# Start-up phase reworked (row norms on the scalar engine, vector-engine ordering, PE warm-up matmuls), and the order of the last attention row's low-part splits

A Trainium2 kernel in raw Bass, reviewed for correctness before it was run.

## The reference

~~~python
import numpy as np
import jax
import jax.numpy as jnp
def _softmax(x, axis=-1):
    return jax.nn.softmax(x, axis=axis)
def _gelu(x):
    return jax.nn.gelu(x, approximate=True)
def _silu(x):
    return jax.nn.silu(x)
def _sigmoid(x):
    return jax.nn.sigmoid(x)
def _layernorm(x, axis=-1, eps=1e-05):
    m = jnp.mean(x, axis=axis, keepdims=True)
    v = jnp.var(x, axis=axis, keepdims=True)
    return (x - m) / jnp.sqrt(v + eps)
def _scatter_add(tgt, idx, src, axis=0):
    return tgt.at[idx].add(src)
def _segment_sum(src, seg, n):
    return jax.ops.segment_sum(src, seg, n)
kernel_name = 'mk_adj_resnorm_d2_adj_r2_a21315'
def setup_inputs(seed: int=0):
    np.random.seed(seed)
    _w = jnp.asarray
    def _rec_inputs():
        import jax
        import jax.numpy as jnp
        _gk = jax.random.key(seed)
        x = -0.000929 + 1 * jax.random.normal(jax.random.fold_in(_gk, 1), (4096, 128), jnp.float32)
        _a = jax.random.bernoulli(jax.random.fold_in(_gk, 2), 0.000976562, (4096, 4096))
        _af = _a.astype(jnp.float32)
        adj = _af
        return (x, adj)
    x, adj = _rec_inputs()
    def _L0_gnn_setup():
        import jax, jax.numpy as jnp
        import numpy as np
        N, D = (4096, 128)
        EDGE_PROB = 0.005
        COS_EPS = 1e-08
        key = jax.random.key(seed)
        kx, ka = jax.random.split(key)
        x = jax.random.normal(kx, (N, D), dtype=jnp.float32)
        adj = (jax.random.uniform(ka, (N, N)) < EDGE_PROB).astype(jnp.float32)
        return {'t': jnp.float32(0.0), 'x': x, 'adj': adj, 'alpha': jnp.float32(0.5), 'beta': jnp.float32(1.0)}
    _L0_gnn_all = _L0_gnn_setup()
    _L0_gnn_in = {k: v for k, v in _L0_gnn_all.items() if k in ('t', 'alpha', 'beta')}
    del _L0_gnn_all
    def _L1_gnn_setup():
        import jax, jax.numpy as jnp
        import numpy as np
        N = 8192
        IN_DIM = 128
        OUT_DIM = 128
        key = jax.random.key(seed)
        k1, k2, k3 = jax.random.split(key, 3)
        X = jax.random.normal(k1, (N, IN_DIM), dtype=jnp.float32)
        adjm = jax.random.uniform(k2, (N, N), dtype=jnp.float32)
        stdv = float(np.sqrt(2.0 / (IN_DIM + OUT_DIM)))
        weights = jax.random.uniform(k3, (IN_DIM, OUT_DIM), dtype=jnp.float32, minval=-stdv, maxval=stdv)
        return {'X': X, 'adjm': adjm, 'weights': weights}
    _L1_gnn_all = _L1_gnn_setup()
    _L1_gnn_in = {k: v for k, v in _L1_gnn_all.items() if k in ('weights',)}
    del _L1_gnn_all
    return {'x': x, 'adj': adj, 'L0_gnn_t': _L0_gnn_in['t'], 'L0_gnn_alpha': _L0_gnn_in['alpha'], 'L0_gnn_beta': _L0_gnn_in['beta'], 'L1_gnn_weights': _L1_gnn_in['weights']}
def reference(x, adj, L0_gnn_t, L0_gnn_alpha, L0_gnn_beta, L1_gnn_weights):
    import jax
    import jax.numpy as jnp
    def _L0_gnn_ref(t, x, adj, alpha, beta):
        import jax, jax.numpy as jnp
        import numpy as np
        N, D = (4096, 128)
        EDGE_PROB = 0.005
        COS_EPS = 1e-08
        deg = jnp.clip(adj.sum(axis=1), 1.0)
        dis = deg ** (-0.5)
        adj_norm = dis[:, None] * adj * dis[None, :]
        diffusion = adj_norm @ x - x
        norms = jnp.maximum(jnp.linalg.norm(x, axis=-1), COS_EPS)
        sim = x @ x.T / (norms[:, None] * norms[None, :])
        attn = jax.nn.softmax(beta * sim * adj, axis=1)
        attn = jax.lax.stop_gradient(attn)
        return diffusion + jax.nn.sigmoid(alpha) * (attn @ x - x)
    def _L1_gnn_ref(X, adjm, weights):
        import jax, jax.numpy as jnp
        import numpy as np
        N = 8192
        IN_DIM = 128
        OUT_DIM = 128
        XW = jnp.matmul(X, weights)
        Y = jnp.matmul(adjm, XW)
        return jax.nn.relu(Y)
    x = _layernorm(x + _L0_gnn_ref(L0_gnn_t, x, adj, L0_gnn_alpha, L0_gnn_beta), axis=-1)
    x = _layernorm(x + _L1_gnn_ref(x, adj, L1_gnn_weights), axis=-1)
    return x
_drawn_inputs = setup_inputs
def setup_inputs(seed=0):
    import zlib
    import numpy as np
    out = dict(_drawn_inputs(seed))
    spreads = {}
    factors = {}
    for name, (base, spread) in spreads.items():
        noise = np.random.default_rng([zlib.crc32(name.encode()), seed]).standard_normal(out[name].shape)
        drawn = base * np.exp(spread * noise) if base else spread * noise
        out[name] = jnp.asarray(drawn.astype(out[name].dtype))
    for name, factor in factors.items():
        out[name] = (out[name] * factor).astype(out[name].dtype)
    return out
~~~

## The kernel before

This version passed the check below.

~~~python
from contextlib import ExitStack
import concourse.bass as bass
from concourse import mybir
ALU = mybir.AluOpType
ACT = mybir.ActivationFunctionType
AX = mybir.AxisListType
F32 = mybir.dt.float32
F16 = mybir.dt.float16
F8 = mybir.dt.float8e4
U8 = mybir.dt.uint8
U32 = mybir.dt.uint32
I32 = mybir.dt.int32
P = 128
K = 4
BANK = 512
BYTE_ONE = 64.0
BYTE_F8 = 2.0
XN_SCALE = 64.0
E_SCALE = 4096.0
X_SCALE = 4096.0
W_SCALE = 128.0
LN_EPS = 1e-5
MIN_NORM = 1e-8
LOWEST = -3.0e38
def two_layer_gnn(nc, x, adj, alpha, beta, weights, out):
    N, D = x.shape
    R = N // P
    B = R // K
    CH = 1024
    C = N // CH
    TC = CH // P
    H = N // BANK
    TH = BANK // P
    LAG = 3
    G = 4
    assert D == P and C == 4 and H == 8 and R == 32 and B == 8
    with ExitStack() as ctx:
        def sb(name, shape, dt):
            return ctx.enter_context(nc.sbuf_tensor(name, shape, dt))
        def psum(name, shape, dt):
            return ctx.enter_context(nc.psum_tensor(name, shape, dt))
        def sem(name):
            return ctx.enter_context(nc.semaphore(name))
        adjT = sb("adjT", [P, R, B, P], U32)
        land = sb("land", [P, 2, CH], F32)
        adj_bytes = sb("adj_bytes", [P, 2, N], U8)
        x_parts = sb("x_parts", [P, R, 2 * D], F16)
        xn_parts = sb("xn_parts", [P, 2, N], F16)
        xn_signed = sb("xn_signed", [P, 2, 2, P], F16)
        scores = sb("scores", [P, N], F32)
        u = sb("u", [P, R, D], F32)
        eT_parts = sb("eT_parts", [P, 4, 2, BANK], F16)
        ident = sb("ident", [P, P], F32)
        col = sb("col", [P, 29], F32)
        norm = sb("norm", [P, R], F32)
        deg = sb("deg", [P, C, R], F32)
        dis = sb("dis", [P, R], F32)
        dis_out = sb("dis_out", [P, R], F32)
        cmax = sb("cmax", [P, H], F32)
        csum = sb("csum", [P, C], F32)
        stats = sb("stats", [P, 6], F32)
        mv = sb("mv", [P, 2, 2], F32)
        def c(n):
            return col[:, n:n + 1]
        alpha_c, beta_c, e_alpha, sigma, u_scale, abs_beta = (c(n) for n in range(6))
        neg_max, total, r_total, gain = (c(n) for n in range(6, 10))
        attn_scale, x_up, dif_scale, w_up, w_down, eps_c = (c(n) for n in range(10, 16))
        great = col[:, 16:18]
        pow2 = col[:, 18:20]
        rpow2 = col[:, 20:22]
        std = col[:, 22:24]
        sign_beta, top = c(24), c(25)
        table_loads = [c(26), c(27), c(28)]
        rstd = sb("rstd", [P, 2], F32)
        norm_r = sb("norm_r", [P, R], F32)
        ps_s = psum("ps_s", [P, 2, BANK], F32)
        ps_e = psum("ps_e", [P, 4, BANK], F32)
        ps_acc = psum("ps_acc", [P, BANK], F32)
        ps_at = psum("ps_at", [P, BANK], F32)
        x_loaded = [sem(f"x_loaded{q}") for q in range(C)]
        small_loaded = sem("small_loaded")
        eps_set = sem("eps_set")
        w_loaded = sem("w_loaded")
        land_full = [sem("land_full0"), sem("land_full1")]
        x_again = [sem(f"x_again{q}") for q in range(C)]
        ident_zero = sem("ident_zero")
        ident_done = sem("ident_done")
        squares_done = sem("squares_done")
        norms2_done = sem("norms2_done")
        root_done = sem("root_done")
        dve_step = sem("dve_step")
        rnorm_done = sem("rnorm_done")
        xn_done = [sem(f"xn_done{q}") for q in range(C)]
        hi_scaled = sem("hi_scaled")
        xnt_turned = sem("xnt_turned")
        xnt_hi = sem("xnt_hi")
        xnt_lo = sem("xnt_lo")
        sign_done = sem("sign_done")
        signed = sem("signed")
        top_done = sem("top_done")
        great_done = sem("great_done")
        great_turned = sem("great_turned")
        great_diag = sem("great_diag")
        great_spread = sem("great_spread")
        scales_done = sem("scales_done")
        alpha_exp = sem("alpha_exp")
        sigma_done = sem("sigma_done")
        x_scaled = sem("x_scaled")
        x_hi = sem("x_hi")
        x_lo = sem("x_lo")
        u_init = sem("u_init")
        cast_done = sem("cast_done")
        adj_turned = sem("adj_turned")
        adj_stored = sem("adj_stored")
        s_done = sem("s_done")
        scores_done = sem("scores_done")
        max_done = sem("max_done")
        exp_done = sem("exp_done")
        e_turned = sem("e_turned")
        e_hi = sem("e_hi")
        e_lo = sem("e_lo")
        attn_part = sem("attn_part")
        u_half = sem("u_half")
        attn_read = sem("attn_read")
        total_done = sem("total_done")
        deg_done = sem("deg_done")
        deg_root = sem("deg_root")
        dis_done = sem("dis_done")
        y_done = sem("y_done")
        y_hi = sem("y_hi")
        y_lo = sem("y_lo")
        staged = sem("staged")
        rows_done = sem("rows_done")
        sums_read = sem("sums_read")
        hi_added = sem("hi_added")
        bn_done = sem("bn_done")
        var_done = sem("var_done")
        std_done = sem("std_done")
        rstd_done = sem("rstd_done")
        x1_done = sem("x1_done")
        x1_turned = sem("x1_turned")
        x1_kept = sem("x1_kept")
        out_done = sem("out_done")
        x1t_done = sem("x1t_done")
        xw_done = sem("xw_done")
        xw_hi = sem("xw_hi")
        xw_lo = sem("xw_lo")
        relu_done = sem("relu_done")
        out_stored = sem("out_stored")
        x_v = x.rearrange("(b p k) d -> p b (k d)", p=P, k=K)
        out_v = out.rearrange("(b p k) d -> b p (k d)", p=P, k=K)
        adj_v = adj.rearrange("(b p k) j -> b k p j", p=P, k=K)
        u_b = u[:, :, :].rearrange("p (b k) d -> p b (k d)", k=K)
        x_again_at = ([land[:, q, :].rearrange("p (r d) -> p r d", d=D) for q in range(2)]
                      + [adj_bytes[:, q, :].bitcast(F32).rearrange("p (r d) -> p r d", d=D) for q in range(2)])
        y_parts = xn_parts[:, :, :].rearrange("p a (r d) -> p r a d", d=D)
        x1t = scores[:, 0:2 * P].rearrange("p (a d) -> p a d", d=P)
        x1_now = scores[:, 2 * P:6 * P].rearrange("p (a d) -> p a d", d=P)
        wts = scores[:, 6 * P:7 * P]
        summed = scores[:, 7 * P:9 * P].rearrange("p (a d) -> p a d", d=P)
        xw_ps = [ps_acc, ps_at]
        wts_early = eT_parts[:, 0, 0, 0:2 * P].bitcast(F32)
        ones2 = eT_parts[0:2, 1, 1, 0:2 * P].bitcast(F32)
        mean = [mv[:, q, 0:1] for q in range(2)]
        var = [mv[:, q, 1:2] for q in range(2)]
        words = [adj_bytes[:, q, :].bitcast(F32) for q in range(2)]
        stage = [adj_bytes[:, q, :].bitcast(U32) for q in range(2)]
        stage8 = [adj_bytes[:, q, :].bitcast(F8).rearrange("p (b i k) -> p b i k", b=B, k=K) for q in range(2)]
        adjT8 = [adjT[:, r, :, :].rearrange("p b i -> p (b i)").bitcast(F8)
                 .rearrange("p (b i k) -> p b i k", b=B, k=K) for r in range(G)]
        adjT_rows = adjT[:, :, :, :].rearrange("p r b i -> p r (b i)")
        block = ctx.enter_context(nc.Block())
        @block.sync
        def _(sp):
            sp.dma_start(u_b[:, 0:2, :], x_v[:, 0:2, :]).then_inc(x_loaded[0], 16)
            sp.dma_start(alpha_c, alpha.rearrange("(a o) -> a o", o=1).to_broadcast([P, 1])).then_inc(small_loaded, 16)
            sp.dma_start(beta_c, beta.rearrange("(a o) -> a o", o=1).to_broadcast([P, 1])).then_inc(small_loaded, 16)
            for q in range(1, C):
                sp.dma_start(u_b[:, 2 * q:2 * q + 2, :], x_v[:, 2 * q:2 * q + 2, :]).then_inc(x_loaded[q], 16)
            sp.dma_start(wts_early, weights).then_inc(w_loaded, 16)
            def land_piece(b, k, i):
                sp.dma_start(land[:, i % 2, :], adj_v[b, k, :, i * CH:(i + 1) * CH]).then_inc(land_full[i % 2], 16)
            for k in range(K):
                for i in range(C):
                    if k * C + i >= 2:
                        sp.wait_ge(cast_done, k * C + (i - 1))
                    land_piece(0, k, i)
            with sp.Fori(1, B) as b:
                for k in range(K):
                    for i in range(C):
                        sp.wait_ge(cast_done, b * (K * C) + (k * C + i - 1))
                        land_piece(b, k, i)
            for q in range(C):
                if q < 2:
                    sp.wait_ge(cast_done, C * R - 1 + q)
                else:
                    sp.wait_ge(scores_done, (R - 3 + q) * H)
                    sp.wait_ge(adj_turned, (R - 3 + q) * 2)
                sp.dma_start(x_again_at[q].rearrange("p (b k) d -> p b (k d)", b=2),
                             x_v[:, 2 * q:2 * q + 2, :]).then_inc(x_again[q], 16)
            sp.wait_ge(e_turned, R * H)
            sp.dma_start(wts, weights).then_inc(w_loaded, 16)
            with sp.Fori(0, B) as b:
                sp.wait_ge(out_done, b * K + K)
                sp.dma_start(out_v[b], u_b[:, b, :]).then_inc(out_stored, 16)
            sp.wait_ge(out_stored, 16 * B)
        @block.gpsimd
        def _(pool):
            nc.gpsimd.memset(ones2, 1.0)
            nc.gpsimd.memset(ident[:, :], 0.0).then_inc(ident_zero, 1)
            pool.wait_ge(ident_zero, 1)
            nc.gpsimd.affine_select(out=ident[:, :], in_=ident[:, :], compare_op=ALU.not_equal, fill=1.0, base=0,
                                    pattern=[[-1, P]], channel_multiplier=1).then_inc(ident_done, 1)
            def unit_rows(q):
                pool.wait_ge(rnorm_done, q + 1)
                nc.gpsimd.tensor_tensor(
                    scores[:, q * CH:(q + 1) * CH].rearrange("p (r d) -> p r d", d=D), u[:, q * TC:(q + 1) * TC, :],
                    norm_r[:, q * TC:(q + 1) * TC].unsqueeze(2).to_broadcast([P, TC, D]),
                    ALU.mult).then_inc(xn_done[q], 1)
            def sign_block(r, q, first=False):
                if not first:
                    pool.wait_ge(s_done, r * H - H)
                nc.gpsimd.tensor_tensor(xn_signed[:, q, :, :], xn_parts[:, :, bass.ds(r * P, P)],
                                        sign_beta.unsqueeze(2).to_broadcast([P, 2, P]), ALU.mult).then_inc(signed, 1)
            unit_rows(1)
            unit_rows(3)
            pool.wait_ge(sign_done, 1)
            pool.wait_ge(xnt_lo, 1)
            sign_block(0, 0, first=True)
            sign_block(1, 1, first=True)
            pool.wait_ge(scales_done, 1)
            for q in range(C):
                x_q, x_both = u[:, q * TC:(q + 1) * TC, :], x_parts[:, q * TC:(q + 1) * TC, :]
                pool.wait_ge(xn_done[q], 1)
                nc.gpsimd.tensor_scalar(x_q, x_q, x_up, 1.0, ALU.mult, ALU.mult).then_inc(x_scaled, 1)
                pool.wait_ge(x_scaled, q + 1)
                nc.gpsimd.tensor_scalar(x_both[:, :, 0:D], x_q, 1.0, 1.0, ALU.mult, ALU.mult).then_inc(x_hi, 1)
                pool.wait_ge(x_hi, q + 1)
                nc.gpsimd.tensor_tensor(x_both[:, :, D:2 * D], x_q, x_both[:, :, 0:D], ALU.subtract).then_inc(x_lo, 1)
            pool.wait_ge(sigma_done, 1)
            for q in range(C):
                pool.wait_ge(x_lo, q + 1)
                v = u[:, q * TC:(q + 1) * TC, :].rearrange("p r d -> p (r d)")
                nc.gpsimd.tensor_scalar(v, v, u_scale, 1.0, ALU.mult, ALU.mult).then_inc(u_init, 1)
            with pool.Fori(2, R - 1, 2) as r:
                sign_block(r, 0)
                sign_block(r + 1, 1)
            pool.wait_ge(dis_done, 1)
            for q in range(C):
                pool.wait_ge(x_again[q], 16)
                y_q = x_again_at[q]
                nc.gpsimd.tensor_tensor(y_q, y_q, norm_r[:, q * TC:(q + 1) * TC].unsqueeze(2).to_broadcast([P, TC, D]),
                                        ALU.mult).then_inc(y_done, 1)
                pool.wait_ge(y_done, q + 1)
                pool.wait_ge(s_done, (R - 1) * H + 2 * q + 2)
                nc.gpsimd.tensor_scalar(y_parts[:, q * TC:(q + 1) * TC, 0, :], y_q, 1.0, 1.0,
                                        ALU.mult, ALU.mult).then_inc(y_hi, 1)
        @block.scalar
        def _(act):
            def squares(q):
                act.wait_ge(x_loaded[q], 16)
                nc.scalar.activation(scores[:, q * CH:(q + 1) * CH],
                                     u[:, q * TC:(q + 1) * TC, :].rearrange("p r d -> p (r d)"),
                                     ACT.Square).then_inc(squares_done, 1)
            def norm_root(q):
                act.wait_ge(norms2_done, q + 1)
                nc.scalar.activation(norm[:, q * TC:(q + 1) * TC], norm[:, q * TC:(q + 1) * TC], ACT.Sqrt,
                                     scale=1.0 / (XN_SCALE * XN_SCALE)).then_inc(root_done, 1)
            act.wait_ge(eps_set, 1)
            nc.scalar.activation(table_loads[0], eps_c, ACT.Sqrt)
            squares(0)
            squares(1)
            for q in range(C):
                norm_root(q)
                if q + 2 < C:
                    squares(q + 2)
            def cast(r, q, i):
                act.wait_ge(land_full[i % 2], r * 32 + 16 * (i // 2 + 1))
                nc.scalar.activation(adj_bytes[:, q, i * CH:(i + 1) * CH], land[:, i % 2, :], ACT.Copy,
                                     scale=BYTE_ONE, accum_out=deg[:, i, bass.ds(r, 1)]).then_inc(cast_done, 1)
            for g in range(H):
                act.wait_ge(xnt_turned, g + 1)
                nc.scalar.activation(xn_parts[:, 0, g * BANK:(g + 1) * BANK], ps_e[:, g % 4, :],
                                     ACT.Copy).then_inc(xnt_hi, 1)
                if g % 2 == 1:
                    cast(0, 0, g // 2)
            act.wait_ge(small_loaded, 32)
            nc.scalar.activation(e_alpha, alpha_c, ACT.Exp, scale=-1.0).then_inc(alpha_exp, 1)
            act.wait_ge(scales_done, 1)
            for q in range(C - 1):
                cast(1, 1, q)
            def exps(r, i):
                if i == 0:
                    act.wait_ge(max_done, r + 1)
                nc.scalar.activation(scores[:, i * CH:(i + 1) * CH], scores[:, i * CH:(i + 1) * CH], ACT.Exp,
                                     bias=neg_max, scale=abs_beta, accum_out=csum[:, i:i + 1]).then_inc(exp_done, 1)
            def e_high(r, h, start):
                act.wait_ge(e_turned, r * H + (h + 1))
                if not (start and h < 4):
                    act.wait_ge(attn_part, r * H + (h - 3))
                nc.scalar.activation(eT_parts[:, h % 4, 0, :], ps_e[:, h % 4, :], ACT.Copy,
                                     scale=E_SCALE).then_inc(e_hi, 1)
            CASTS = (3, 4, 6, 7)
            def row(r, q, start=False):
                exps(r, 0)
                exps(r, 1)
                if start:
                    cast(1, 1, C - 1)
                for h in range(H):
                    e_high(r, h, start)
                    if h == 1:
                        exps(r, 2)
                    if h == 2:
                        exps(r, 3)
                    if h in CASTS:
                        cast(r + 2, q, CASTS.index(h))
            def late_row(r, q):
                exps(r, 0)
                exps(r, 1)
                for h in range(H):
                    e_high(r, h, False)
                    if h == 1:
                        exps(r, 2)
                    if h == 2:
                        exps(r, 3)
                    if r == R - 2 and h == 3:
                        act.wait_ge(deg_done, 1)
                        nc.scalar.activation(dis[:, :], dis[:, :], ACT.Sqrt).then_inc(deg_root, 1)
                    if h == H - 2:
                        nc.scalar.activation(table_loads[1 + q], eps_c, ACT.Sqrt if q else ACT.Exp)
            row(0, 0, start=True)
            row(1, 1)
            with act.Fori(2, R - 3, 2) as r:
                row(r, 0)
                row(r + 1, 1)
            late_row(R - 2, 0)
            late_row(R - 1, 1)
            def root(r, q, base):
                act.wait_ge(var_done, r + (base + 1))
                nc.scalar.activation(std[:, q:q + 1], var[q], ACT.Sqrt, bias=eps_c).then_inc(std_done, 1)
            def turned_out(r, n):
                act.wait_ge(x1_done, r + 1)
                nc.scalar.activation(u[:, r, :], x1_now[:, n, :], ACT.Copy).then_inc(x1_kept, 1)
                act.wait_ge(x1_turned, r + 1)
                nc.scalar.activation(x1t[:, n % 2, :], ps_s[:, n % 2, 0:P], ACT.Copy).then_inc(x1t_done, 1)
            def xw_high(r, n):
                act.wait_ge(xw_done, r + 1)
                nc.scalar.activation(x_parts[:, r, 0:D], xw_ps[n % 2][:, 0:P], ACT.Copy,
                                     scale=w_up).then_inc(xw_hi, 1)
            def step(r, n, lag):
                if lag >= 5:
                    xw_high(r - 5, (n + 3) % G)
                if lag >= 4:
                    turned_out(r - 4, n)
                root(r, n % 2, 0)
            for r in range(2 * G):
                step(r, r % G, r)
            with act.Fori(2 * G, R - G + 1, G) as r:
                for n in range(G):
                    step(r + n, n, 5)
            for r in range(R - G, R):
                xw_high(r - 1, (r - 1) % G)
                turned_out(r, r % G)
            xw_high(R - 1, (R - 1) % G)
            def sum_high(r, n):
                act.wait_ge(rows_done, r + (R + 1))
                nc.scalar.activation(summed[:, n % 2, :], ps_e[:, n, 0:D], ACT.Copy, scale=w_down).then_inc(hi_scaled, 1)
            sum_high(0, 0)
            for r in range(1, G):
                sum_high(r, r)
                root(r - 1, (r - 1) % 2, R)
            with act.Fori(G, R - G + 1, G) as r:
                for n in range(G):
                    sum_high(r + n, n)
                    root(r + (n - 1), (n + 1) % 2, R)
            root(R - 1, 1, R)
        @block.vector
        def _(dve):
            steps = [0]
            def link(ins):
                steps[0] += 1
                ins.then_inc(dve_step, 1)
                dve.wait_ge(dve_step, steps[0])
            nc.vector.memset(eps_c, LN_EPS).then_inc(eps_set, 1)
            nc.vector.memset(top, 0.0).then_inc(xw_lo, 2)
            dve.wait_ge(small_loaded, 32)
            link(nc.vector.tensor_scalar(sign_beta, beta_c, 0.0, 2.0, ALU.is_ge, ALU.mult))
            link(nc.vector.tensor_scalar(sign_beta, sign_beta, -1.0, None, ALU.add))
            nc.vector.tensor_scalar(abs_beta, beta_c, sign_beta, None, ALU.mult).then_inc(sign_done, 1)
            def norms2(q):
                dve.wait_ge(squares_done, q + 1)
                link(nc.vector.tensor_reduce(norm[:, q * TC:(q + 1) * TC],
                                             scores[:, q * CH:(q + 1) * CH].rearrange("p (r d) -> p r d", d=D),
                                             AX.X, ALU.add))
                nc.vector.tensor_scalar(norm[:, q * TC:(q + 1) * TC], norm[:, q * TC:(q + 1) * TC],
                                        MIN_NORM * MIN_NORM, None, ALU.max).then_inc(norms2_done, 1)
            def rnorm(q):
                dve.wait_ge(root_done, q + 1)
                nc.vector.reciprocal(norm_r[:, q * TC:(q + 1) * TC], norm[:, q * TC:(q + 1) * TC]).then_inc(rnorm_done, 1)
            def unit_rows(q):
                dve.wait_ge(rnorm_done, q + 1)
                nc.vector.tensor_tensor(
                    scores[:, q * CH:(q + 1) * CH].rearrange("p (r d) -> p r d", d=D), u[:, q * TC:(q + 1) * TC, :],
                    norm_r[:, q * TC:(q + 1) * TC].unsqueeze(2).to_broadcast([P, TC, D]),
                    ALU.mult).then_inc(xn_done[q], 1)
            def xnt_low(g):
                dve.wait_ge(xnt_hi, g + 1)
                nc.vector.tensor_tensor(xn_parts[:, 1, g * BANK:(g + 1) * BANK], ps_e[:, g % 4, :],
                                        xn_parts[:, 0, g * BANK:(g + 1) * BANK], ALU.subtract).then_inc(xnt_lo, 1)
            norms2(0)
            norms2(1)
            rnorm(0)
            rnorm(1)
            unit_rows(0)
            norms2(2)
            norms2(3)
            rnorm(2)
            unit_rows(2)
            rnorm(3)
            xnt_low(0)
            xnt_low(1)
            dve.wait_ge(w_loaded, 16)
            link(nc.vector.tensor_reduce(great[:, 1:2], wts_early, AX.X, ALU.max, apply_absolute_value=True))
            nc.vector.tensor_reduce(great[:, 0:1], norm[:, :], AX.X, ALU.max).then_inc(great_done, 1)
            xnt_low(2)
            xnt_low(3)
            dve.wait_ge(great_turned, 1)
            link(nc.vector.tensor_reduce(top[0:2, :], ps_at[0:2, 0:P], AX.X, ALU.max))
            nc.vector.tensor_scalar(pow2[0:2, :], ident[0:2, 0:2], top[0:2, :], None,
                                    ALU.mult).then_inc(great_diag, 1)
            xnt_low(4)
            xnt_low(5)
            dve.wait_ge(great_spread, 1)
            link(nc.vector.tensor_scalar(pow2, ps_at[:, 2 * P:2 * P + 2], 1e-30, 1e30, ALU.max, ALU.min))
            link(nc.vector.tensor_scalar(pow2.bitcast(I32), pow2.bitcast(I32), 0x7F800000, None, ALU.bitwise_and))
            link(nc.vector.reciprocal(rpow2, pow2))
            nc.vector.tensor_scalar(x_up, rpow2[:, 0:1], X_SCALE / XN_SCALE, None, ALU.mult).then_inc(scales_done, 1)
            dve.wait_ge(scales_done, 1)
            xnt_low(6)
            xnt_low(7)
            def store_adj(r, g):
                dve.wait_ge(adj_turned, 2 * r + (g + 1))
                nc.vector.tensor_copy(adjT_rows[:, r, g * BANK:(g + 1) * BANK],
                                      ps_at[:, :].bitcast(U32)).then_inc(adj_stored, 1)
            def mask(r, q, h, start=False):
                dve.wait_ge(s_done, r * H + (h + 1))
                if not start:
                    dve.wait_ge(e_turned, r * H + (h + 1 - H))
                dve.wait_ge(cast_done, r * C + (h // 2 + 1))
                o = h * BANK
                nc.vector.tensor_tensor_reduce(
                    scores[:, o:o + BANK].rearrange("p (k q) -> p k q", k=K),
                    ps_s[:, h % 2, :].rearrange("p (k q) -> p k q", k=K),
                    adj_bytes[:, q, o:o + BANK].rearrange("p (q k) -> p k q", k=K),
                    1.0 / (XN_SCALE * XN_SCALE * BYTE_ONE), LOWEST, ALU.mult, ALU.max, cmax[:, h:h + 1]
                ).wait_op(sign_done, 1, "sem-ge").then_inc(scores_done, 1)
            def row_max(r):
                dve.wait_ge(scores_done, r * H + H)
                nc.vector.tensor_reduce(top, cmax[:, :], AX.X, ALU.max, negate=True).then_inc(top_done, 1)
                dve.wait_ge(top_done, r + 1)
                nc.vector.tensor_scalar(neg_max, top, abs_beta, None, ALU.mult).then_inc(max_done, 1)
            def e_low(r, h):
                dve.wait_ge(e_hi, r * H + (h + 1))
                nc.vector.scalar_tensor_tensor(eT_parts[:, h % 4, 1, :], ps_e[:, h % 4, :], E_SCALE,
                                               eT_parts[:, h % 4, 0, :], ALU.mult, ALU.subtract).then_inc(e_lo, 1)
            def attn_add(r):
                dve.wait_ge(attn_part, r * H + H)
                dve.wait_ge(total_done, 3 * r + 3)
                nc.vector.scalar_tensor_tensor(u[:, r, :], ps_acc[:, 0:D], gain, u[:, r, :],
                                               ALU.mult, ALU.add).then_inc(u_half, 1)
                dve.wait_ge(u_half, r + 1)
                nc.vector.scalar_tensor_tensor(u[:, r, :], ps_acc[:, D:2 * D], gain, u[:, r, :],
                                               ALU.mult, ALU.add).then_inc(attn_read, 1)
            def total_step(r, n):
                if n == 0:
                    dve.wait_ge(exp_done, r * C + C)
                    ins = nc.vector.tensor_reduce(total, csum[:, :], AX.X, ALU.add)
                elif n == 1:
                    dve.wait_ge(total_done, 3 * r + 1)
                    ins = nc.vector.reciprocal(r_total, total)
                else:
                    dve.wait_ge(total_done, 3 * r + 2)
                    ins = nc.vector.tensor_scalar(gain, r_total, attn_scale, None, ALU.mult)
                ins.then_inc(total_done, 1)
            store_adj(0, 0)
            for h in range(H):
                mask(0, 0, h, start=True)
                if h == 1:
                    store_adj(0, 1)
            row_max(0)
            dve.wait_ge(alpha_exp, 1)
            link(nc.vector.tensor_scalar(sigma, e_alpha, 1.0, None, ALU.add))
            link(nc.vector.reciprocal(sigma, sigma))
            nc.vector.tensor_scalar(u_scale, pow2[:, 0:1], sigma, -XN_SCALE / X_SCALE,
                                    ALU.mult, ALU.mult).then_inc(sigma_done, 1)
            link(nc.vector.tensor_scalar(w_up, rpow2[:, 1:2], W_SCALE, None, ALU.mult))
            link(nc.vector.tensor_scalar(w_down, pow2[:, 1:2], 1.0 / (W_SCALE * BYTE_F8), None, ALU.mult))
            link(nc.vector.tensor_scalar(dif_scale, pow2[:, 0:1], XN_SCALE / (X_SCALE * BYTE_F8), None, ALU.mult))
            link(nc.vector.tensor_scalar(attn_scale, pow2[:, 0:1], sigma, XN_SCALE / (X_SCALE * E_SCALE),
                                         ALU.mult, ALU.mult))
            def row(r, q, start=False, degrees=False):
                for h in range(H):
                    if degrees and h == 2:
                        dve.wait_ge(cast_done, C * R)
                        link(nc.vector.tensor_reduce(dis[:, :], deg[:, :, :].rearrange("p a r -> p r a"), AX.X, ALU.add))
                        nc.vector.tensor_scalar(dis[:, :], dis[:, :], 1.0 / BYTE_ONE, 1.0,
                                                ALU.mult, ALU.max).then_inc(deg_done, 1)
                    if degrees and h == 5:
                        dve.wait_ge(deg_root, 1)
                        link(nc.vector.reciprocal(dis[:, :], dis[:, :]))
                        nc.vector.tensor_scalar(norm_r[:, :], dis[:, :], x_up, None, ALU.mult).then_inc(dis_done, 1)
                        nc.vector.tensor_scalar(dis_out[:, :], dis[:, :], dif_scale, None, ALU.mult).then_inc(dis_done, 1)
                    if h == 2 and not start:
                        attn_add(r - 1)
                    mask(r + 1, 1 - q, h)
                    if h == H - 1:
                        row_max(r + 1)
                    if h in (0, 2):
                        store_adj(r + 1, h // 2)
                    e_low(r, h)
                    if 4 <= h <= 6:
                        total_step(r, h - 4)
            def stage_block(r, q):
                nc.vector.tensor_copy(stage[q], adjT_rows[:, r, :]).then_inc(staged, 1)
            def y_low(q):
                dve.wait_ge(y_hi, q + 1)
                nc.vector.tensor_tensor(y_parts[:, q * TC:(q + 1) * TC, 1, :], x_again_at[q],
                                        y_parts[:, q * TC:(q + 1) * TC, 0, :], ALU.subtract).then_inc(y_lo, 1)
            row(0, 0, start=True)
            dve.wait_ge(u_init, C)
            row(1, 1)
            with dve.Fori(2, R - 3, 2) as r:
                row(r, 0)
                row(r + 1, 1)
            row(R - 2, 0, degrees=True)
            y_low(0)
            y_low(1)
            for h in range(H):
                if h == 2:
                    attn_add(R - 2)
                if h == 5:
                    y_low(2)
                e_low(R - 1, h)
                if 4 <= h <= 6:
                    total_step(R - 1, h - 4)
            y_low(3)
            attn_add(R - 1)
            dve.wait_ge(y_lo, C)
            stage_block(G, 0)
            stage_block(G + 1, 1)
            dve.wait_ge(dis_done, 2)
            def spread(r, q, base):
                dve.wait_ge(relu_done if base else sums_read, r + 1)
                nc.vector.bn_stats(stats[:, :], u[:, r, :]).wait_op(sign_done, 1, "sem-ge").then_inc(bn_done, 1)
                dve.wait_ge(bn_done, r + (base + 1))
                nc.vector.bn_aggr(mv[:, q, :], stats[:, :]).wait_op(sign_done, 1, "sem-ge").then_inc(var_done, 1)
            def head0(r, n):
                nc.vector.scalar_tensor_tensor(u[:, r, :], ps_e[:, n, 0:D], dis_out[:, bass.ds(r, 1)], u[:, r, :],
                                               ALU.mult, ALU.add).then_inc(hi_added, 1)
                dve.wait_ge(hi_added, r + 1)
                nc.vector.scalar_tensor_tensor(u[:, r, :], ps_e[:, n, D:2 * D], dis_out[:, bass.ds(r, 1)], u[:, r, :],
                                               ALU.mult, ALU.add).then_inc(sums_read, 1)
                spread(r, n % 2, 0)
            def head1(r, n):
                dve.wait_ge(hi_scaled, r + 1)
                nc.vector.scalar_tensor_tensor(summed[:, n % 2, :], ps_e[:, n, D:2 * D], w_down, summed[:, n % 2, :],
                                               ALU.mult, ALU.add).then_inc(sums_read, 1)
                dve.wait_ge(sums_read, r + (R + 1))
                nc.vector.scalar_tensor_tensor(u[:, r, :], summed[:, n % 2, :], 0.0, u[:, r, :],
                                               ALU.max, ALU.add).then_inc(relu_done, 1)
                spread(r, n % 2, R)
            def normalise(r, n, base, wait=True):
                q = n % 2
                dve.wait_ge(std_done, r + (base + 1))
                nc.vector.reciprocal(rstd[:, q:q + 1], std[:, q:q + 1]).then_inc(rstd_done, 1)
                dve.wait_ge(rstd_done, r + (base + 1))
                if base == 0 and wait:
                    dve.wait_ge(x1_turned, r - 3)
                    dve.wait_ge(x1_kept, r - 3)
                nc.vector.tensor_scalar(x1_now[:, n, :] if base == 0 else u[:, r, :], u[:, r, :],
                                        mean[q], rstd[:, q:q + 1], ALU.subtract,
                                        ALU.mult).then_inc(x1_done if base == 0 else out_done, 1)
            def xw_low(r, n):
                dve.wait_ge(xw_hi, r + 1)
                nc.vector.scalar_tensor_tensor(x_parts[:, r, D:2 * D], xw_ps[n % 2][:, 0:P], w_up,
                                               x_parts[:, r, 0:D], ALU.mult, ALU.subtract).then_inc(xw_lo, 1)
            def step(r, n, lag, more=True):
                dve.wait_ge(rows_done, r + 1)
                if lag >= G and more:
                    stage_block(r + 2, n % 2)
                head0(r, n)
                if lag >= 5:
                    xw_low(r - 5, (n + 3) % G)
                if lag >= 1:
                    normalise(r - 1, (n + 3) % G, 0, lag >= 5)
            for r in range(2 * G):
                step(r, r % G, r)
            with dve.Fori(2 * G, R - 2 * G + 1, G) as r:
                for n in range(G):
                    step(r + n, n, 5)
            for r in range(R - G, R):
                step(r, r % G, 5, r + 2 < R)
                if r + 2 >= R:
                    stage_block(G + r + 2 - R, r % 2)
            normalise(R - 1, (R - 1) % G, 0)
            for r in range(R - 5, R):
                xw_low(r, r % G)
            dve.wait_ge(x1_kept, R)
            def last_step(r, n, more=True, stage_next=True):
                dve.wait_ge(rows_done, r + (R + 1))
                if stage_next:
                    stage_block(r + 2, n % 2)
                head1(r, n)
                if more:
                    normalise(r - 1, (n + 3) % G, R)
            for r in range(G):
                last_step(r, r, r >= 1, False)
            with dve.Fori(G, R - 2 * G + 1, G) as r:
                for n in range(G):
                    last_step(r + n, n)
            for r in range(R - G, R):
                last_step(r, r % G, True, r + 2 < R)
            normalise(R - 1, (R - 1) % G, R)
        @block.tensor
        def _(pe):
            pe.wait_ge(ident_done, 1)
            for g in range(H):
                pe.wait_ge(xn_done[g // 2], 1)
                if g >= 4:
                    pe.wait_ge(xnt_lo, g - 3)
                for n in range(TH):
                    t = TH * g + n
                    ins = nc.tensor.transpose(ps_e[:, g % 4, n * P:(n + 1) * P], scores[:, t * P:(t + 1) * P],
                                              ident[:, :])
                ins.then_inc(xnt_turned, 1)
                if g == 5:
                    pe.wait_ge(great_done, 1)
                    nc.tensor.transpose(ps_at[0:2, 0:P], great, ident[:, :]).then_inc(great_turned, 1)
                if g == 6:
                    pe.wait_ge(great_diag, 1)
                    nc.tensor.matmul(ps_at[:, 2 * P:2 * P + 2], ones2, pow2[0:2, :],
                                     start=True, stop=True).then_inc(great_spread, 1)
            def turn_adj(r, q, g, first=False):
                if first:
                    pe.wait_ge(scales_done, 1)
                pe.wait_ge(cast_done, r * C + (2 * g + 2))
                if not first:
                    pe.wait_ge(adj_stored, 2 * r + g)
                for n in range(TH):
                    b = TH * g + n
                    ins = nc.tensor.transpose(ps_at[:, n * P:(n + 1) * P], words[q][:, b * P:(b + 1) * P], ident[:, :])
                ins.then_inc(adj_turned, 1)
            def cosines(r, q, h, start=False):
                if start:
                    pe.wait_ge(xnt_lo, h + 1)
                if h == 0:
                    pe.wait_ge(signed, r + 1)
                if not (start and h < 2):
                    pe.wait_ge(scores_done, r * H + (h - 1))
                o = h * BANK
                for part, other in ((0, 0), (0, 1), (1, 0)):
                    ins = nc.tensor.matmul(ps_s[:, h % 2, :], xn_signed[:, q, part, :], xn_parts[:, other, o:o + BANK],
                                           start=(part == 0 and other == 0), stop=(part == 1))
                ins.then_inc(s_done, 1)
            def turn_e(r, h, start=False):
                if h % 2 == 0:
                    pe.wait_ge(exp_done, r * C + (h // 2 + 1))
                if not (start and h < 4):
                    pe.wait_ge(e_lo, r * H + (h - 3))
                for n in range(TH):
                    t = TH * h + n
                    ins = nc.tensor.transpose(ps_e[:, h % 4, n * P:(n + 1) * P], scores[:, t * P:(t + 1) * P],
                                              ident[:, :])
                ins.then_inc(e_turned, 1)
            def attend(r, h, start=False):
                pe.wait_ge(e_lo, r * H + (h + 1))
                if h == 0 and not start:
                    pe.wait_ge(attn_read, r)
                if start and h % 2 == 0:
                    pe.wait_ge(x_lo, h // 2 + 1)
                for n in range(TH):
                    t = TH * h + n
                    nc.tensor.matmul(ps_acc[:, 0:2 * D], eT_parts[:, h % 4, 0, n * P:(n + 1) * P], x_parts[:, t, :],
                                     start=(t == 0), stop=(t == R - 1), skip_group_check=True)
                    ins = nc.tensor.matmul(ps_acc[:, 0:D], eT_parts[:, h % 4, 1, n * P:(n + 1) * P],
                                           x_parts[:, t, 0:D], start=False, stop=(t == R - 1), skip_group_check=True)
                ins.then_inc(attn_part, 1)
            def row(r, q, start=False, left=2):
                for h in range(H):
                    turn_e(r, h, start)
                    if left and h in (0, 2):
                        turn_adj(r + 1, 1 - q, h // 2)
                    if h >= LAG:
                        attend(r, h - LAG, start)
                    elif h == 1 and not start:
                        attend(r - 1, H - 1)
                    if left and 1 <= h < H - 1:
                        cosines(r + 1, 1 - q, h + 1)
                for h in range(H - LAG, H - 1):
                    attend(r, h, start)
                    if left > 1:
                        cosines(r + 2, q, h - (H - LAG))
            turn_adj(0, 0, 0, first=True)
            for h in range(H):
                cosines(0, 0, h, start=True)
                if h == 1:
                    turn_adj(0, 0, 1)
            cosines(1, 1, 0)
            cosines(1, 1, 1)
            row(0, 0, start=True)
            row(1, 1)
            with pe.Fori(2, R - 3, 2) as r:
                row(r, 0)
                row(r + 1, 1)
            row(R - 2, 0, left=1)
            row(R - 1, 1, left=0)
            attend(R - 1, H - 1)
            def add_tile(n, lhs, t, y):
                b, k = t // K, t % K
                return nc.tensor.matmul(ps_e[:, n, 0:2 * D], lhs[:, b, :, k], y[t],
                                        start=(t == 0), stop=(t == R - 1))
            def turn_x1(r, n):
                pe.wait_ge(x1_done, r + 1)
                nc.tensor.transpose(ps_s[:, n % 2, 0:P], x1_now[:, n, :], ident[:, :]).then_inc(x1_turned, 1)
            def x1_w(r, n):
                pe.wait_ge(x1t_done, r + 1)
                pe.wait_ge(xw_lo, r + 1)
                nc.tensor.matmul(xw_ps[n % 2][:, 0:P], x1t[:, n % 2, :], wts, start=True, stop=True).then_inc(xw_done, 1)
            def whole_row(r, n, y, layer):
                pe.wait_ge(staged, r + (layer * (R - G) - G + 1))
                pe.wait_ge(sums_read, r + (layer * R + 1 - G))
                for t in range(R):
                    ins = add_tile(n, stage8[n % 2], t, y)
                    if t == 0:
                        ins.wait_op(ident_done, 1, "sem-ge")
                    if layer == 0 and t == R // 2:
                        turn_x1(r - G, n)
                ins.then_inc(rows_done, 1)
                if layer == 0:
                    x1_w(r - G, n)
            y_tiles = [y_parts[:, t, :, :] for t in range(R)]
            xw_tiles = [x_parts[:, t, :] for t in range(R)]
            pe.wait_ge(e_lo, R * H)
            for r in range(G):
                for t in range(R):
                    if r == 0 and t % TC == 0:
                        pe.wait_ge(y_lo, t // TC + 1)
                    ins = add_tile(r, adjT8[r], t, y_tiles)
                ins.then_inc(rows_done, 1)
            pe.wait_ge(w_loaded, 32)
            with pe.Fori(G, R - G + 1, G) as r:
                for n in range(G):
                    whole_row(r + n, n, y_tiles, 0)
            def first_tiles(r, moments):
                for t in range(R - 2 * G):
                    if r == 0 and t == 0:
                        pe.wait_ge(xw_lo, R - 2 * G + 2)
                    if t == 0:
                        pe.wait_ge(sums_read, R - G + r + 1)
                    add_tile(r, adjT8[r], t, xw_tiles)
                    if t in moments:
                        work, n = moments[t]
                        work(R - G + n, n)
            def last_tiles(r):
                for t in range(R - 2 * G, R):
                    pe.wait_ge(xw_lo, t + 1 + 2)
                    ins = add_tile(r, adjT8[r], t, xw_tiles)
                ins.then_inc(rows_done, 1)
            first_tiles(0, {2: (turn_x1, 0), 16: (x1_w, 0), 18: (turn_x1, 1)})
            first_tiles(1, {2: (x1_w, 1), 4: (turn_x1, 2), 11: (x1_w, 2), 13: (turn_x1, 3), 20: (x1_w, 3)})
            last_tiles(0)
            last_tiles(1)
            for r in range(2, G):
                first_tiles(r, {})
                last_tiles(r)
            with pe.Fori(G, R - G + 1, G) as r:
                for n in range(G):
                    whole_row(r + n, n, xw_tiles, 1)
_INS = ["x", "adj", "L0_gnn_alpha", "L0_gnn_beta", "L1_gnn_weights"]
def kernel(**inputs):
    import numpy as _np
    import concourse.bacc as _bacc
    from concourse import mybir as _mybir
    from concourse.bass_utils import run_bass_kernel_spmd as _run
    nc = _bacc.Bacc("TRN2", target_bir_lowering=False, num_devices=1, dynamic_dma_scratch_size=1024)
    arrays, args = {}, []
    for name in _INS:
        a = _np.ascontiguousarray(inputs[name])
        arrays[f"in_{name}"] = a
        args.append(nc.dram_tensor(f"in_{name}", a.shape, _mybir.dt.from_np(a.dtype), kind="ExternalInput").ap())
    res = nc.dram_tensor("out_0", (4096, 128), _mybir.dt.float32, kind="ExternalOutput").ap()
    two_layer_gnn(nc, *args, res)
    r = _run(nc, [arrays], core_ids=[0])
    return r.results[0]["out_0"]
~~~

## The change

The change shortens the start of the kernel. For the last two quarters of x, the scalar engine sums each row's squares through its accumulator output, so the vector engine no longer reduces them, and the vector queue is reordered around that. Thirty identity matmuls keep the tensor engine busy while x loads and the norms are computed, so its clock is up when the real work begins. Near the end of attention, the second quarter's low-part split moves into the last row's loop, so the vector engine does not stall on GpSimd for that quarter before serving that row.

~~~diff
--- before.py
+++ after.py
@@ -30,8 +30,9 @@
     C = N // CH
     TC = CH // P
     H = N // BANK
     TH = BANK // P
+    WARM = 30
     LAG = 3
     G = 4
     assert D == P and C == 4 and H == 8 and R == 32 and B == 8
     with ExitStack() as ctx:
@@ -261,20 +262,28 @@
                 act.wait_ge(x_loaded[q], 16)
                 nc.scalar.activation(scores[:, q * CH:(q + 1) * CH],
                                      u[:, q * TC:(q + 1) * TC, :].rearrange("p r d -> p (r d)"),
                                      ACT.Square).then_inc(squares_done, 1)
+            def block_squares(q):
+                act.wait_ge(x_loaded[q], 16)
+                for r in range(q * TC, (q + 1) * TC):
+                    ins = nc.scalar.activation(scores[:, r * P:(r + 1) * P], u[:, r, :], ACT.Square,
+                                               accum_out=norm[:, r:r + 1])
+                ins.then_inc(squares_done, 1)
             def norm_root(q):
                 act.wait_ge(norms2_done, q + 1)
                 nc.scalar.activation(norm[:, q * TC:(q + 1) * TC], norm[:, q * TC:(q + 1) * TC], ACT.Sqrt,
                                      scale=1.0 / (XN_SCALE * XN_SCALE)).then_inc(root_done, 1)
             act.wait_ge(eps_set, 1)
             nc.scalar.activation(table_loads[0], eps_c, ACT.Sqrt)
             squares(0)
             squares(1)
-            for q in range(C):
-                norm_root(q)
-                if q + 2 < C:
-                    squares(q + 2)
+            norm_root(0)
+            block_squares(2)
+            norm_root(1)
+            block_squares(3)
+            norm_root(2)
+            norm_root(3)
             def cast(r, q, i):
                 act.wait_ge(land_full[i % 2], r * 32 + 16 * (i // 2 + 1))
                 nc.scalar.activation(adj_bytes[:, q, i * CH:(i + 1) * CH], land[:, i % 2, :], ACT.Copy,
                                      scale=BYTE_ONE, accum_out=deg[:, i, bass.ds(r, 1)]).then_inc(cast_done, 1)
@@ -388,11 +397,12 @@
             link(nc.vector.tensor_scalar(sign_beta, sign_beta, -1.0, None, ALU.add))
             nc.vector.tensor_scalar(abs_beta, beta_c, sign_beta, None, ALU.mult).then_inc(sign_done, 1)
             def norms2(q):
                 dve.wait_ge(squares_done, q + 1)
-                link(nc.vector.tensor_reduce(norm[:, q * TC:(q + 1) * TC],
-                                             scores[:, q * CH:(q + 1) * CH].rearrange("p (r d) -> p r d", d=D),
-                                             AX.X, ALU.add))
+                if q < 2:
+                    link(nc.vector.tensor_reduce(norm[:, q * TC:(q + 1) * TC],
+                                                 scores[:, q * CH:(q + 1) * CH].rearrange("p (r d) -> p r d", d=D),
+                                                 AX.X, ALU.add))
                 nc.vector.tensor_scalar(norm[:, q * TC:(q + 1) * TC], norm[:, q * TC:(q + 1) * TC],
                                         MIN_NORM * MIN_NORM, None, ALU.max).then_inc(norms2_done, 1)
             def rnorm(q):
                 dve.wait_ge(root_done, q + 1)
@@ -409,11 +419,11 @@
                                         xn_parts[:, 0, g * BANK:(g + 1) * BANK], ALU.subtract).then_inc(xnt_lo, 1)
             norms2(0)
             norms2(1)
             rnorm(0)
-            rnorm(1)
             unit_rows(0)
             norms2(2)
+            rnorm(1)
             norms2(3)
             rnorm(2)
             unit_rows(2)
             rnorm(3)
@@ -533,11 +543,11 @@
                 row(r, 0)
                 row(r + 1, 1)
             row(R - 2, 0, degrees=True)
             y_low(0)
-            y_low(1)
             for h in range(H):
                 if h == 2:
+                    y_low(1)
                     attn_add(R - 2)
                 if h == 5:
                     y_low(2)
                 e_low(R - 1, h)
@@ -623,8 +633,10 @@
             normalise(R - 1, (R - 1) % G, R)
         @block.tensor
         def _(pe):
             pe.wait_ge(ident_done, 1)
+            for _ in range(WARM):
+                nc.tensor.matmul(ps_acc[:, 0:P], ident[:, :], ident[:, :], start=True, stop=True)
             for g in range(H):
                 pe.wait_ge(xn_done[g // 2], 1)
                 if g >= 4:
                     pe.wait_ge(xnt_lo, g - 3)
~~~

## The check

The check is the build for the chip, then a run in the instruction-level simulator with its race detector on. The run must end, and the outputs must be finite and agree with the reference within bounds. The ways it can end:

A. it passes
B. a data race: two accesses to the same memory (SBUF, PSUM or DRAM) that nothing orders, a PSUM bank conflict among them
C. a semaphore race: a wait that different increments can meet, or an increment or clear that is not ordered with a wait and can change what the wait sees
D. deadlock or hang: instructions wait on each other for ever, whether the build finds the cycle, the simulator stops, or the run times out
E. NaN or inf turns up in an output or on the way
F. wrong values: finite, but they differ from the reference by more than the check allows
G. a read of memory that was never written or still holds another tile's data, or an access out of bounds
H. the build refuses the kernel: no space, an operand or instruction that the hardware rules do not allow, or a check of the builder such as low-precision accumulation
I. the chip stops the program with an error

## The review, before the run

**Accumulated norms (least trusted).** `block_squares(q)` issues eight activations, each with `accum_out=norm[:, r:r+1]`, and only the last one increments `squares_done`.

- The scalar engine is a strict in-order queue (Trainium skill, PSUM page), so the last completion covers the first seven. The passing version already relies on this on GpSimd: `memset(ones2, 1.0)` has no increment and is covered by the next memset's `ident_zero`.
- The accumulator output overwrites rather than adds to old contents. `exps` writes the same `csum` column every row with no clear, and `cast` writes `deg` with no initialisation.
- Back-to-back accumulating activations already occur in `exps(r, 0)` followed by `exps(r, 1)`.
- For q = 2 the columns are 16..23 of `norm`, and for q = 3 they are 24..31. These match `norm[:, q * TC:(q + 1) * TC]` in `norms2`.

**Counts.** `squares_done` rises to 1, 2, 3, 4 through `squares(0)`, `squares(1)`, `block_squares(2)` and `block_squares(3)`. `norms2(q)` waits for q+1. `norms2_done`, `root_done` and `rnorm_done` are still raised in the order q = 0, 1, 2, 3, because `rnorm(1)` still precedes `rnorm(2)`. `link` counts `steps` while the program is traced, so two fewer links leave its waits consistent.

**Deadlock in the new interleaving.**

- Scalar order: sq0, sq1, root0, bsq2, root1, bsq3, root2, root3.
- Vector order: n0, n1, r0, unit0, n2, r1, n3, r2, unit2, r3.
- n2 needs bsq2, which sits behind root0, and root0 needs only n0.
- r1 needs root1, which needs n1 and sits behind bsq2.
- n3 needs bsq3, which sits behind root1.
- r2 needs root2, which needs n2. r3 needs root3, which needs n3.
- There is no cycle. GpSimd's `unit_rows(1)` merely starts later.

**Missing link for q ≥ 2.** The clamp reads values written by the scalar engine, and `dve.wait_ge(squares_done, q + 1)` orders that. The vector engine no longer writes those columns first, so there is no same-engine dependency to protect. The later `tensor_reduce(great[:, 0:1], norm[:, :]...)` runs after `rnorm(3)` has waited for `root_done` = 4.

**`scores` reuse.** The squares for q = 2 and 3 are written to `scores` and never read. `unit_rows(2)` and GpSimd's `unit_rows(3)` overwrite them after `rnorm_done` ≥ 3 and ≥ 4, and those follow from `squares_done`. The in-place scaling of `u` waits for `xn_done[q]`, which comes after the squares have read it.

**Warm-up matmuls.** They follow `pe.wait_ge(ident_done, 1)`, so `ident` is fully written. They write only `ps_acc[:, 0:P]`, each with `start=True, stop=True`. No other engine touches `ps_acc` until `attn_add(0)`. The first real use, `attend(0, 0)`, is on the same queue and starts with `start=(t == 0)` over 256 columns, which clears the bits and overwrites. The fp32 operands and shapes are legal, and `x1_w` already issues the same kind of matmul. The loop variable `_` is only a local name.

**`y_low(1)` move.**

- `y_lo` is still raised for q = 0, 1, 2, 3, so PE's `pe.wait_ge(y_lo, t // TC + 1)` keeps its meaning.
- Its wait, `y_hi` ≥ 2, depends on GpSimd, on `x_again[1]` (`cast_done` ≥ 128), on `dis_done`, and on `s_done` ≥ 31·8+4 = 252.
- The vector queue passed the masks of row 31 and `dis_done` in `row(R - 2, 0, degrees=True)`. None of these needs an `e_low` of row 31, so the vector queue cannot block itself.
- It writes `xn_parts[:, 1, 1024:2048]`, whose last cosine readers are blocks 2 and 3 of row 31, covered by 252.
- Its input is `land[:, 1, :]`, which nothing rewrites. `stage_block` still follows `dve.wait_ge(y_lo, C)`.

**Numerics.** A sum of 128 squares in fp32 in the scalar accumulator differs from the vector reduction only by rounding. The clamp, the root scale and the reciprocal are unchanged.

Chances: A 94%, B 2%, C 0.5%, D 1%, E 0.5%, F 1%, G 0.3%, H 0.5%, I 0.2%.

Forecast: A.

## The result

The version passed the check.

## Which parts matter

Each of these was run through the same check:

- the change without its part at lines 537 to 627 (from `y_low(1)`) of the kernel before: passed the check

## Why

The version passed. A second run, with the order of the low-part splits put back as before and without the warm-up matmuls, also passed. So the norm part passes under both placements of `y_low(1)`. No run isolates `block_squares`, the vector reordering or the warm-up matmuls. What follows on those is read from the code, and every slip named here is not run.

**Accumulated norms.** `block_squares(q)` writes eight separate columns through `accum_out=norm[:, r:r+1]`: 16 to 23 for q = 2 and 24 to 31 for q = 3. Only the last activation carries `ins.then_inc(squares_done, 1)`. The scalar queue runs in order, so that increment stands for all eight, and `dve.wait_ge(squares_done, q + 1)` holds the clamp behind it. No clear is needed: `exps` reuses the same `csum` columns every row without one. Had each activation raised `squares_done`, the wait for 3 would have been met after one block of quarter 2. The clamp could then have run over columns not yet written.

**The two queues.** Quarter 3's squares stand behind `norm_root(1)` on the scalar queue, and that root needs `norms2(1)`. The vector queue has `norms2(1)` before `norms2(3)`, so both advance. With `norms2(3)` and `norms2(1)` swapped, the vector engine would wait for squares the scalar engine could not reach: a deadlock. `rnorm(1)` moves down but stays ahead of `rnorm(2)`. That matters because `rnorm_done` is a plain count. With those two swapped, GpSimd's `unit_rows(1)`, waiting for 2, could be released by quarter 2's reciprocal and read reciprocals of quarter 1 not yet written to `norm_r`.

**The dropped reduction.** For q ≥ 2 the vector engine no longer writes `norm` before the clamp, so the semaphore from the scalar engine is the only order needed. `link` counts at trace time, so the omitted calls leave `dve_step` consistent. The squares left in `scores` are only scratch; `unit_rows(2)` and `unit_rows(3)` overwrite them after `rnorm_done`, which follows those squares.

**Warm-up matmuls.** They stand after `pe.wait_ge(ident_done, 1)`, so `ident` is complete. Ahead of that wait they would have read it with nothing ordering the read. They write `ps_acc[:, 0:P]`, which no other engine reads before `attn_add(0)`. The first matmul of `attend(0, 0)` runs later on the same queue, covers `ps_acc[:, 0:2 * D]` and has `start=(t == 0)`. The Trainium skill's PSUM page says that the first matmul of a group clears the bits and overwrites, so the identity products vanish. Without that flag the product left by the last of them would have been added into the first attention row's sum.

**The moved split.** `y_low(1)` needs `y_hi` at 2. GpSimd gets there after `dis_done`, `x_again[1]` (behind `cast_done` at 128) and `s_done` at 31·8 + 4 = 252. Blocks 2 and 3 of row 31 need masks up to block 1 of that row, which the vector engine issued in `row(R - 2, 0, degrees=True)`. No `e_low` of row 31 is involved, so the wait cannot block itself. The split still precedes `y_low(2)` and `dve.wait_ge(y_lo, C)`. Placed after that wait, it would deadlock the vector queue. Placed after `y_low(3)`, PE's wait for `y_lo` at 2 could be met by another quarter's split.

The evidence does not settle whether the start-up became faster, or how close the new norms are to the old ones beyond agreement within the bounds.

## On a chip

The pass leaves open whether, on a chip, the increment on the eighth activation also covers the accumulator writes of the first seven. The Trainium skill's VectorE page reports a ScalarE accumulator output read stale by the very next operation when no semaphore stands between; here a semaphore does stand before the reader, but only the last of the eight activations raises it. No timing run is shown, so whether thirty matmuls raise the PE clock in time is also open.

## The review in hindsight

The forecast was right. The deciding step was writing out both queues ("Scalar order: sq0, sq1, root0, bsq2, root1, bsq3, root2, root3" against the vector order) and resolving each wait to an earlier one. Checking that `rnorm_done` and `y_lo` still count in quarter order was as important.

One supporting argument is weaker than it looks. For the seven activations without an increment, the review cites "`memset(ones2, 1.0)` has no increment and is covered by the next memset's `ident_zero`". That precedent is on GpSimd and involves no accumulator output. The `exps` precedent shows back-to-back accumulation, but each of those activations carries its own `exp_done`. The conclusion rests on the in-order scalar queue, which the review also states.

The review's count for the moved split (`s_done` at 252, from row 31's blocks 0 to 3) holds. The run without the move passed as well, so the two orders are equally sound in the simulator.

## What to carry to other kernels

When work moves from one engine to another, write both queues in order and resolve every wait to an instruction already issued, then check that each counting semaphore still rises in the order its waits assume. Where only the last of several compute instructions raises a semaphore, confirm that they share one engine's in-order queue and that the reader is ordered behind that increment. Before putting dummy matmuls into an accumulator bank, check that no accumulation group is open in that bank, since their start flag clears the bits of the whole bank in the quadrants they write; that every other engine's access to the bank is ordered before or after them; and that the next real group is ordered after them and begins with a start flag in the quadrants it will use.
